# A change to a kernel

A Trainium2 kernel in raw Bass for eight cores. Each change is traced through the code before it is run; then its result is given, and at the end why.

## The inputs

From the reference program:

~~~python
kernel_name = 'mk_sandwich_d1_jaxref_1024_8283ee'
def setup_inputs(seed: int = 0):
    np.random.seed(seed)
    _w = jnp.asarray
    def _L0_attn_setup():
        import jax, jax.numpy as jnp
        import numpy as np
        D_MODEL = 1024
        N_HEADS = 16
        HEAD_DIM = 64
        WINDOW = 512
        ROPE_BASE = 10000.0
        def _rope_tables(L, hd, dtype):
            inv_freq = 1.0 / ROPE_BASE ** (jnp.arange(0, hd, 2, dtype=jnp.float32) / hd)
            freqs = jnp.arange(L, dtype=jnp.float32)[:, None] * inv_freq[None, :]
            cos = jnp.repeat(jnp.cos(freqs), 2, axis=-1).astype(dtype)
            sin = jnp.repeat(jnp.sin(freqs), 2, axis=-1).astype(dtype)
            return (cos, sin)
        def _rotate_half(x):
            x1 = x[..., ::2]
            x2 = x[..., 1::2]
            return jnp.stack((-x2, x1), axis=-1).reshape(x.shape)
        key = jax.random.key(seed)
        k1, k2, k3 = jax.random.split(key, 3)
        x = jax.random.normal(k1, (1, 4096, D_MODEL), jnp.float32)
        w_qkv = jax.random.normal(k2, (D_MODEL, 3 * D_MODEL), jnp.float32) * 0.02
        w_out = jax.random.normal(k3, (D_MODEL, D_MODEL), jnp.float32) * 0.02
        return {'x': x, 'w_qkv': w_qkv, 'w_out': w_out}
    _L0_attn_in = _L0_attn_setup()
    def _L0_ffn_setup():
        import jax, jax.numpy as jnp
        import numpy as np
        DIM = 1024
        def _reference_tuple_inner(x, W_r, W_k, W_v, mu_r, mu_k):
            B, T, C = x.shape
            x_prev = jnp.concatenate([jnp.zeros((B, 1, C), x.dtype), x[:, :-1, :]], axis=1)
            xr = mu_r * x + (1.0 - mu_r) * x_prev
            xk = mu_k * x + (1.0 - mu_k) * x_prev
            r = jax.nn.sigmoid(jnp.einsum('btc,dc->btd', xr, W_r))
            k = jnp.einsum('btc,dc->btd', xk, W_k)
            k_act = jnp.square(jax.nn.relu(k))
            out = r * jnp.einsum('btc,dc->btd', k_act, W_v)
            new_state = x[:, -1, :]
            return (out, new_state)
        key = jax.random.key(seed)
        ks = jax.random.split(key, 6)
        B, T, C = (8, 2048, DIM)
        x = jax.random.normal(ks[0], (B, T, C), dtype=jnp.float32)
        s = 1.0 / np.sqrt(C)
        W_r = jax.random.uniform(ks[1], (C, C), jnp.float32, -s, s)
        W_k = jax.random.uniform(ks[2], (C, C), jnp.float32, -s, s)
        W_v = jax.random.uniform(ks[3], (C, C), jnp.float32, -s, s)
        mu_r = jax.random.uniform(ks[4], (C,), jnp.float32)
        mu_k = jax.random.uniform(ks[5], (C,), jnp.float32)
        return {'x': x, 'W_r': W_r, 'W_k': W_k, 'W_v': W_v, 'mu_r': mu_r, 'mu_k': mu_k}
    _L0_ffn_in = _L0_ffn_setup()
    _d = {
        "L0_attn_x": _L0_attn_in["x"],
        "L0_attn_w_qkv": _L0_attn_in["w_qkv"],
        "L0_attn_w_out": _L0_attn_in["w_out"],
        "L0_ffn_W_r": _L0_ffn_in["W_r"],
        "L0_ffn_W_k": _L0_ffn_in["W_k"],
        "L0_ffn_W_v": _L0_ffn_in["W_v"],
        "L0_ffn_mu_r": _L0_ffn_in["mu_r"],
        "L0_ffn_mu_k": _L0_ffn_in["mu_k"],
    }
    _x0 = _d["L0_attn_x"]
    _d["L0_attn_x"] = jax.random.normal(jax.random.fold_in(jax.random.key(seed), 1), (4, 4096, 1024), dtype=_x0.dtype)
    del _x0
    return _d
~~~

## The kernel

This version passes the check below. Parts that the changes do not touch are left out, as marked.

~~~python
import numpy as np
import ml_dtypes
import concourse.bass as bass
import concourse.mybir as mybir
from concourse.bass_utils import run_bass_kernel_spmd
from contextlib import ExitStack
F32 = mybir.dt.float32
BF16 = mybir.dt.bfloat16
AF = mybir.ActivationFunctionType
ALU = mybir.AluOpType
AX = mybir.AxisListType
bfloat16 = ml_dtypes.bfloat16
D = 1024
NH = 16
HD = 64
EXT = 2560
NT = 20
QT0 = 3
# ... lines 19 to 24 left out
RV = 6
PR = 4
TS = 16
LATE = 18
SEMS = (
# ... lines 30 to 32 left out
    "mv1", "rstd1", "xln", "mm", "free0", "free1", "free2", "free3", "free4", "free5", "free6", "free7", "nat",
# ... lines 34 to 36 left out
)
MM_SLOT = {"x": -3, "k0": 1, "k1": 2, "q0": 3, "kt": 6, "q1": 6, "v0": 8, "qt": 9, "v1": 11, "ot": 40, "w0": 42, "w1":
    46}
STEP_SLOT = {"xload": -15, "tabload": -24, "stats1": -8, "rstd1": -7, "norm1": -6, "stats2a": 43, "stats2b": 48, "rstd2":
# ... lines 41 to 59 stand in the diff
EX_LAG = 3
PT_LAG = 4
AV_LAG = 10
FK0 = 319
# ... lines 64 to 66 left out
UNITS = [("fk", 0), ("fk", 1), ("fk", 2), ("fk", 3), ("fk", 4), ("fk", 5), ("fk", 6), ("fk", 7), ("fr", 0), ("fr", 1),
         ("fr", 2), ("fr", 3), ("fv", 0), ("fv", 1), ("fr", 4), ("fr", 5), ("fv", 2), ("fv", 3), ("fv", 4),
# ... lines 69 to 79 left out
DIF_LEAD = 3
RMIX_LAG = 5
SMIX_LAG = 5
OUT_LAG = {"ff": 2, "rstd4": 2, "nb4": 2, "t2": 5, "ob": 6, "store": 6, "res": -2}
# ... lines 84 to 90 stand in the diff
SPLIT = 640
HEAD_END = 59
N_FIRST = -30
def slot_table():
    table = {}
# ... lines 96 to 107 stand in the diff
    for t in range(4, 8):
        table[("mask", TS * t + MASK_OFF)] = t
    for i in range(5):
        for what, off in EARLY_SLOT.items():
            table[(what, TS * (QT0 + i) + off)] = i
    for i in range(5, 17):
        sup, o = divmod(i - 1, 4)
        for what, off in ITEM_SLOT.items():
            table[(what, ITEM0[sup] + ITEM_STEP[sup] * o + off)] = i
# ... lines 117 to 126 left out
    for sup in range(4):
        for i, (kind, j) in enumerate(UNITS):
# ... lines 129 to 132 left out
            table[(kind, n)] = 8 * sup + j
            if kind == "fv":
                table[("ff", n + OUT_LAG["ff"])] = 8 * sup + j
                if j % 2 == 1:
                    g = 4 * sup + j // 2
                    for what in ("rstd4", "nb4", "t2", "ob", "store", "res"):
                        lag = LAST_OB[g] if what == "ob" and g in LAST_OB else OUT_LAG[what]
                        table[(what, n + lag)] = g
# ... lines 141 to 148 stand in the diff
AT = slot_table()
N_LAST = max(max(n for what, n in AT), TS * (NT - 1) + S_OFF + 15 + AV_LAG + MX_LAG) + 1
# ... lines 151 to 176 stand in the diff
                else:
                    bank = (6, 7, 0, 2, 4)[count % 5] if n < ALL_SLOT else (6, 7, 0, 2, 4, 1, 3, 5)[count % 8]
                table[(kind, t)] = (len(table), bank, uses.get(bank, 0))
                uses[bank] = uses.get(bank, 0) + 1
                count += 1
    return table
MMI = mm_units()
def rope_units():
    table = {}
    for n in range(N_FIRST, N_LAST):
        for i, kind in enumerate(("k0", "k1", "q0", "q1")):
# ... lines 188 to 192 left out
def mm_no(kind, t):
    return MMI[(kind, t)][0] + 1
# ... lines 195 to 206 left out
    for before in range(no - 1, max(no - 5, -1), -1):
# ... lines 208 to 216 left out
    return evict_no(QT0 + t, h // 2) if no >= AV_LAG and h in (11, 13, 15) else None
def rope_no(t, i):
    return ROPE[(t, i)]
# ... lines 220 to 226 stand in the diff
    d_wv = nc.dram_tensor("wv", [D, D], F32, kind="ExternalInput").ap()
    d_tabs = nc.dram_tensor("tabs", [128, EXT], F32, kind="ExternalInput").ap()
    d_mus = nc.dram_tensor("mus", [128, 16], F32, kind="ExternalInput").ap()
    d_consts = nc.dram_tensor("consts", [128, 8], F32, kind="ExternalInput").ap()
    d_ident = nc.dram_tensor("ident", [128, 128], BF16, kind="ExternalInput").ap()
    d_mq = nc.dram_tensor("mq", [128, 5 * 640], BF16, kind="ExternalInput").ap()
    d_out = nc.dram_tensor("out", [OUT_T, D], F32, kind="ExternalOutput").ap()
    d_wff = nc.dram_tensor("wff", [3, D, D], BF16, kind="Internal").ap()
    d_spill = nc.dram_tensor("x2spill", [NQ * 128, D], F32, kind="Internal").ap()
    es = ExitStack()
    S = {n: es.enter_context(nc.semaphore(n)) for n in SEMS}
# ... lines 238 to 244 left out
    with es:
        consts = es.enter_context(nc.sbuf_tensor("sb_consts", [128, 8], F32))
        mus = es.enter_context(nc.sbuf_tensor("sb_mus", [128, 16], F32))
        ident = es.enter_context(nc.sbuf_tensor("sb_ident", [128, 128], BF16))
        wbig = es.enter_context(nc.sbuf_tensor("wbig", [128, 24 * 1024], BF16))
        CE = consts[:, 2:3]
# ... lines 251 to 256 stand in the diff
            wout_b = sb("wout_b", [128, 8 * 1024], BF16)
            kT = sb("kT", [128, 8 * R * 128], BF16)
            v_nat = sb("v_nat", [128, RV * 1024], BF16)
# ... lines 260 to 264 left out
            kqnat = sb("kqnat", [128, 2048], BF16)
# ... lines 266 to 269 left out
            Pn = sb("Pn", [128, PR * 1280], BF16)
            PT = sb("PT", [128, PR * 1280], BF16)
# ... lines 272 to 288 left out
            tmpA = tmpAB[:, 0:1024]
            tmpB = tmpAB[:, 1024:2048]
            knat = kqnat[:, 0:1024]
            qnat = kqnat[:, 1024:2048]
            qE = qEO[:, 0:2048]
            qO = qEO[:, 2048:4096]
# ... lines 295 to 306 left out
            def empty_sem(kind, t):
                return S["free%d" % MMI[(kind, t)][1]]
            def empty_cnt(kind, t):
                return MMI[(kind, t)][2] + 1
            def wait_bank(pe, kind, t):
                bank, uses = MMI[(kind, t)][1:]
                if uses > 0:
                    pe.wait_ge(S["free%d" % bank], uses)
                if bank < 6 and uses == HEAD_USES.get(bank, 0):
                    pe.wait_ge(S["mx"], NQ * 16)
                    if bank % 2 == 1:
                        pe.wait_ge(S["oev"], NQ * 3)
            def wait_head(pe, bank):
                if HEAD_USES.get(bank, 0) > 0:
                    pe.wait_ge(S["free%d" % bank], HEAD_USES[bank])
# ... lines 322 to 345 left out
            def xlt_part(t, lo, n):
                if t < 2:
                    return t1h[:, t * 1024 + lo:t * 1024 + lo + n]
# ... lines 349 to 354 stand in the diff
                pieces = []
                for kb in range(5):
                    if t == QT0 and kb == 0:
                        continue
                    col = base + kb * 128
# ... lines 360 to 367 left out
            def x2_tile(i):
                if i < 5:
                    return x_tile(i + QT0)
                if i < 9:
                    home = (tmpAB, tmpAB, xb, xb)[i - 5]
                    j = (i - 5) % 2
                else:
                    j = (i - 9) % 3 - 1
                    home = xb if j < 0 else tmpAB
# ... lines 377 to 388 left out
            def inputs_turned(eng, sup):
                if sup == 0:
                    eng.wait_ge(empty_sem("tx", 4), empty_cnt("tx", 4))
# ... lines 392 to 403 left out
            def sync_program(sync):
                for dst, src in ((consts, d_consts), (ident, d_ident), (mus, d_mus)):
                    sync.dma_start(out=dst[:], in_=src).then_inc(S["setup"], 16)
                for n in range(N_FIRST, N_LAST):
                    at = head_at(n, PT_LAG)
                    if at is not None and at[1] % 2 == 1:
                        pr = pair_no(at[0], at[1] // 2)
                        sync.wait_ge(S["ex"], 2 * pr + 2)
                        if pr >= PR:
                            sync.wait_ge(S["av"], pr - PR + 1)
                        b = (pr % PR) * 1280
                        sync.dma_start_transpose(out=bass.AP(PT, b, [[PR * 1280, 128], [128, 10], [1, 128]]),
                                                 in_=Pn[:, b:b + 1280]).then_inc(ptsem(pr), 16)
                    t = tile_at(n, "xload")
# ... lines 418 to 437 left out
                    t = tile_at(n, "tabload")
                    if t is not None:
                        if t >= 4:
                            done = "k1" if t - 4 < QT0 else "q1"
                            sync.wait_ge(empty_sem(done, t - 4), empty_cnt(done, t - 4))
# ... lines 443 to 448 left out
                    for m, (what, last, cast) in enumerate((("wfk", "k1", "castk"), ("wfr", "q1", "castr"),
                                                            ("wfv", "v1", "castv"))):
                        c = tile_at(n, what)
                        if c is not None:
                            if c == 0:
                                sync.wait_ge(S[cast], 128)
                                sync.wait_ge(S["mm"], mm_no(last, NT - 1))
# ... lines 456 to 476 left out
                    if i is not None:
# ... lines 478 to 480 left out
                        if o == 0 and sup == 2:
                            sync.wait_ge(S["mm"], mm_no("fk", 7))
# ... lines 483 to 501 left out
                    if g is not None:
# ... lines 503 to 506 left out
                        lo = SPLIT if g == 15 else 0
                        written(sync, g)
                        sync.dma_start(out=d_out[g * 128:(g + 1) * 128, lo:1024], in_=res_tile(g)[:, lo:1024]).then_inc(
                            S["store%d" % (g % 6)], 16)
                for g in range(10, 16):
                    sync.wait_ge(S["store%d" % (g % 6)], 16 * (g // 6 + 1) + (16 if g == 15 else 0))
            def transposes(pe, kind, t, src, base):
                col = 2 * mm_col(kind, t)
                for c in range(8):
# ... lines 516 to 565 stand in the diff
                    pe.wait_ge(empty_sem("kt", t), empty_cnt("kt", t))
                    pe.wait_ge(empty_sem("qt", t), empty_cnt("qt", t))
                wait_scores_read(pe, no)
                p, odd = divmod(h, 2)
                qq = qO if odd else qE
# ... lines 571 to 576 left out
            def weighted(pe, t, p):
                pr = pair_no(t, p)
                first_kb = 1 if t == QT0 else 0
                pe.wait_ge(ptsem(pr), 16 * (pr // PR + 1))
                if p == 0:
                    pe.wait_ge(empty_sem("v1", t), empty_cnt("v1", t))
                wait_scores_read(pe, 2 * pr + 1 + AV_LAG)
                for odd in range(2):
                    h = 2 * p + odd
                    col = weighted_col(t, p) + odd * 64
                    for kb in range(first_kb, 5):
                        pc = (pr % PR) * 1280 + (odd * 5 + kb) * 128
                        vc = ((t - 4 + kb) % RV) * 1024 + h * 64
                        last = pe.matmul(PSf[:, col:col + 64], PT[:, pc:pc + 128], v_nat[:, vc:vc + 64],
                                         start=(kb == first_kb), stop=(kb == 4))
                last.then_inc(S["av"], 1)
            def tensor_program(pe):
                pe.wait_ge(S["setup"], 48)
                for n in range(N_FIRST, N_LAST):
                    t = tile_at(n, "x")
# ... lines 597 to 647 stand in the diff
                        pe.wait_ge(S["oev"], evict_no(t, 7) + 1)
                        transposes(pe, "ot", t, onat, 0)
                    for h, kind in enumerate(("w0", "w1")):
# ... lines 651 to 657 stand in the diff
                            for c in range(8):
                                last = pe.matmul(PSf[:, col:col + 512], oTs[:, c * 128:(c + 1) * 128],
                                                 wout_b[:, c * 1024 + h * 512:c * 1024 + h * 512 + 512],
                                                 start=(c == 0), stop=(c == 7))
                            last.then_inc(S["mm"], 1)
                    at = head_at(n, AV_LAG)
                    if at is not None and at[1] % 2 == 1:
                        weighted(pe, at[0], at[1] // 2)
                    at = head_at(n, 0)
                    if at is not None:
                        scores(pe, *at)
                    i = tile_at(n, "tx")
                    if i is not None:
                        wait_bank(pe, "tx", i)
# ... lines 672 to 676 left out
                        last.then_inc(S["mm"], 1)
                    u = tile_at(n, "fk")
                    if u is not None:
# ... lines 680 to 686 left out
                        wait_bank(pe, "fk", u)
# ... lines 688 to 691 left out
                        last.then_inc(S["mm"], 1)
                    u = tile_at(n, "fr")
                    if u is not None:
# ... lines 695 to 700 left out
                        wait_bank(pe, "fr", u)
# ... lines 702 to 706 left out
                        last.then_inc(S["mm"], 1)
                    u = tile_at(n, "fv")
                    if u is not None:
# ... lines 710 to 713 left out
                        if j == 0:
                            pe.wait_ge(empty_sem("fk", sup * 8 + 7), empty_cnt("fk", sup * 8 + 7))
                        wait_bank(pe, "fv", u)
# ... lines 717 to 720 left out
                        last.then_inc(S["mm"], 1)
            def rope(ve, kind, t, i):
                no = rope_no(t, i)
                base = mm_col(kind, t)
                toff = (no % 2) * 512
# ... lines 726 to 728 left out
                ve.wait_ge(S["mm"], mm_no(kind, t))
# ... lines 730 to 732 left out
                ve.tensor_tensor(bass.AP(tmpAB, 1024 + toff, [[2048, 128], [64, 8], [32, 2], [1, 32]]),
                                 bass.AP(PS, base + 32, [[4096, 128], [64, 8], [-32, 2], [1, 32]]),
                                 bass.AP(tabs, tb + 64, [[512, 128], [0, 8], [32, 2], [1, 32]]),
                                 ALU.mult).then_inc(empty_sem(kind, t), 1)
            def row_max(ve, t, h):
                no = head_no(t, h)
                lo = 128 if t == QT0 else 0
# ... lines 740 to 748 left out
                dst = (no % 4) * 640
# ... lines 750 to 753 left out
            def attended(ve, t, p):
                pr = pair_no(t, p)
                ve.wait_ge(S["av"], pr + 1)
                if p == 5:
# ... lines 758 to 760 left out
                    ve.wait_ge(S["mm"], mm_no("ot", t - 1) if t > QT0 else mm_no("v1", 2))
# ... lines 762 to 778 left out
            def norm3(ve, i):
                ve.wait_ge(S["rstd3"], i + 1)
                if i >= 1:
                    ve.wait_ge(S["mm"], mm_no("tx", i - 1))
                ve.tensor_scalar(xl2_part(i, 0, 1024), x2_tile(i), stat2(st3, i, 12, 1),
                                 stat2(st3, i, 14, 1), ALU.subtract, ALU.mult).then_inc(S["xl2"], 1)
            def mix_chunk(ve, u):
                sup, c = divmod(u, 8)
                cur = x2_home[sup]
                if c == 0:
                    inputs_turned(ve, sup)
                    if sup == 1:
                        ve.wait_ge(S["av"], NQ * 8)
                        for pr in range(NQ * 8 - PR, NQ * 8):
                            ve.wait_ge(ptsem(pr), 16 * (pr // PR + 1))
                    if sup >= 2:
                        ve.wait_ge(S["mm"], mm_no("fr", (sup - 2) * 8 + 7))
# ... lines 796 to 807 left out
            def scaled_difference(sc, u):
                sup, c = divmod(u, 8)
                if u == 8:
                    sc.wait_ge(S["mix0"], 32)
                    sc.wait_ge(empty_sem("q1", NT - 1), empty_cnt("q1", NT - 1))
# ... lines 813 to 817 left out
            def difference(gp, u):
                sup, c = divmod(u, 8)
                cur = x2_home[sup]
                if c == 0:
# ... lines 822 to 824 left out
                    if sup >= 2:
                        gp.wait_ge(S["mm"], mm_no("fr", (sup - 2) * 8 + 7))
# ... lines 827 to 833 left out
            def pool_mix(gp, v):
# ... lines 835 to 837 left out
                if step == 0:
                    gp.wait_ge(S["dif"], c + 1)
                    if c == 0:
                        gp.wait_ge(S["mm"], mm_no("tx", 4))
# ... lines 842 to 850 left out
                else:
                    gp.tensor_tensor(d, mixf[:], xp, ALU.add).then_inc(S["mix0"], 1)
                    if c == 7:
                        gp.wait_ge(S["mix0"], 32)
                        gp.tensor_copy(bass.AP(x2T, 15, [[8448, 128], [528, 8], [1, 1]]),
                                       bass.AP(x2T, 527, [[8448, 128], [528, 8], [1, 1]])).then_inc(S["mix0"], 1)
            def outputs(eng, g):
                lo = SPLIT if g == 15 else 0
# ... lines 859 to 863 left out
            def ff_out(ve, u):
                g, h = divmod(u, 2)
                col = mm_col("fv", u)
                ve.wait_ge(S["mm"], mm_no("fv", u))
                ve.wait_ge(empty_sem("fr", u), empty_cnt("fr", u))
# ... lines 869 to 873 left out
                ve.tensor_tensor(ffb[:, fo:fo + 512], PSf[:, col:col + 512],
                                 rb[:, (u % 4) * 512:(u % 4) * 512 + 512], ALU.mult).then_inc(empty_sem("fv", u), 1)
                ve.drain()
                ve.bn_stats(stat2(st4, g, 6 * h, 6), ffb[:, fo:fo + 512])
                if h == 1:
                    ve.drain()
# ... lines 880 to 888 stand in the diff
                    at = head_at(n, AV_LAG + MX_LAG)
                    if at is not None and at[1] in (11, 13, 15):
                        attended(ve, at[0], at[1] // 2)
                    for i, kind in ((0, "k0"), (1, "k1"), (2, "q0"), (3, "q1")):
# ... lines 893 to 897 left out
                    t = tile_at(n, "stats1")
# ... lines 899 to 904 left out
                    t = tile_at(n, "norm1")
                    if t is not None:
                        ve.wait_ge(S["rstd1"], t + 1)
                        if t >= 2:
                            ve.wait_ge(S["mm"], mm_no("x", t - 2))
# ... lines 910 to 912 left out
                    if t is not None:
                        ve.wait_ge(empty_sem("w0", t), empty_cnt("w0", t))
                        ve.bn_stats(stat(st2, t, 0, 6), t1[:, 0:512])
                    t = tile_at(n, "stats2b")
                    if t is not None:
                        ve.wait_ge(empty_sem("w1", t), empty_cnt("w1", t))
# ... lines 919 to 952 left out
            def exps(sc, t, h):
                no = head_no(t, h)
                pr = no // 2
                lo = 128 if t == QT0 else 0
                sc.wait_ge(S["mx"], no + 1)
                if no == 0:
                    sc.wait_ge(S["pzero"], 1)
                if h % 2 == 0 and pr >= PR:
                    sc.wait_ge(ptsem(pr), 16 * (pr // PR))
                if h == 0 and t >= QT0 + 2:
                    sc.wait_ge(S["oev"], evict_no(t - 2, 7) + 1)
                src = (no % 4) * 640
                dst = (pr % PR) * 1280 + (h % 2) * 640
# ... lines 966 to 968 left out
            def x2T_out(sc, i):
                col = 2 * mm_col("tx", i)
                sc.wait_ge(S["mm"], mm_no("tx", i))
                src = PSb[:, col:col + 1024].rearrange("p (c f) -> p c f", c=8)
                if i == 0:
                    dst = bass.AP(x2T, 15, [[8448, 128], [528, 8], [1, 1]])
                    src = src[:, :, 127:128]
                else:
                    dst = bass.AP(x2T, 16 + (i - 1) * 128, [[8448, 128], [528, 8], [1, 128]])
                sc.activation(dst, src, AF.Copy).then_inc(empty_sem("tx", i), 1)
            def kact_out(sc, u):
                sup, j = divmod(u, 8)
                col = mm_col("fk", u)
                sc.wait_ge(S["mm"], mm_no("fk", u))
                sc.activation(PSf[:, col:col + 512], PSf[:, col:col + 512], AF.Relu).then_inc(S["relu"], 1)
                sc.wait_ge(S["relu"], u + 1)
                if sup > 0 and j == 0:
                    sc.wait_ge(S["mm"], mm_no("fv", sup * 8 - 1))
                sc.activation(kaT[:, j * 512:(j + 1) * 512], PSf[:, col:col + 512],
                              AF.Square).then_inc(empty_sem("fk", u), 1)
            def sig_out(sc, u):
                col = mm_col("fr", u)
                r = rb[:, (u % 4) * 512:(u % 4) * 512 + 512]
                sc.wait_ge(S["mm"], mm_no("fr", u))
                if u == 0:
                    sc.wait_ge(S["mx"], NQ * 16)
                if u >= 4:
                    sc.wait_ge(empty_sem("fv", u - 4), empty_cnt("fv", u - 4))
                sc.activation(r, PSf[:, col:col + 512], AF.Sigmoid).then_inc(empty_sem("fr", u), 1)
            def scalar_program(sc):
                sc.wait_ge(S["setup"], 48)
                for n in range(N_FIRST, N_LAST):
                    at = head_at(n, EX_LAG)
# ... lines 1002 to 1004 left out
                    if t is not None:
                        col = 2 * mm_col("x", t)
                        sc.wait_ge(S["mm"], mm_no("x", t))
                        sc.activation(xlt_part(t, 0, 1024), PSb[:, col:col + 1024],
                                      AF.Copy).then_inc(empty_sem("x", t), 1)
                    t = tile_at(n, "kt")
                    if t is not None:
                        col = 2 * mm_col("kt", t)
                        sc.wait_ge(S["mm"], mm_no("kt", t))
                        sc.activation(bass.AP(kT, (t % R) * 128, [[8 * R * 128, 128], [R * 128, 8], [1, 128]]),
                                      PSb[:, col:col + 1024].rearrange("p (c f) -> p c f", c=8),
                                      AF.Copy).then_inc(empty_sem("kt", t), 1)
                    for h, kind in enumerate(("v0", "v1")):
                        t = tile_at(n, kind)
                        if t is not None:
                            col = mm_col(kind, t)
                            vc = (t % RV) * 1024 + h * 512
                            sc.wait_ge(S["mm"], mm_no(kind, t))
                            if h == 0 and t - RV >= QT0 - 4 and t >= RV and t - RV + 4 >= QT0:
                                sc.wait_ge(S["av"], pair_no(min(t - RV + 4, NT - 1), 7) + 1)
                            sc.activation(v_nat[:, vc:vc + 512], PSf[:, col:col + 512],
                                          AF.Copy).then_inc(empty_sem(kind, t), 1)
                    t = tile_at(n, "qt")
                    if t is not None:
                        col = 2 * mm_col("qt", t)
                        par = (t % 2) * 1024
                        sc.wait_ge(S["mm"], mm_no("qt", t))
                        sc.activation(qE[0:64, par:par + 1024], PSb[0:64, col:col + 1024], AF.Copy)
                        sc.activation(qO[64:128, par:par + 1024], PSb[64:128, col:col + 1024],
                                      AF.Copy).then_inc(empty_sem("qt", t), 1)
                    t = tile_at(n, "ot")
                    if t is not None:
                        col = 2 * mm_col("ot", t)
                        sc.wait_ge(S["mm"], mm_no("ot", t))
                        sc.activation(oTs[:], PSb[:, col:col + 1024], AF.Copy).then_inc(empty_sem("ot", t), 1)
                    for h, kind in enumerate(("w0", "w1")):
                        t = tile_at(n, kind)
                        if t is not None:
                            col = mm_col(kind, t)
                            sc.wait_ge(S["mm"], mm_no(kind, t))
                            if t > QT0 and h == 0:
                                sc.wait_ge(S["x2"], t - QT0)
                            sc.activation(t1[:, h * 512:h * 512 + 512], PSf[:, col:col + 512],
                                          AF.Copy).then_inc(empty_sem(kind, t), 1)
# ... lines 1049 to 1051 left out
                    u = tile_at(n, "fk")
                    if u is not None:
                        kact_out(sc, u)
                    u = tile_at(n, "fr")
                    if u is not None:
                        sig_out(sc, u)
                    i = tile_at(n, "tx")
# ... lines 1059 to 1061 left out
                    if i is not None and i >= 5:
# ... lines 1063 to 1065 left out
                        else:
                            sc.wait_ge(S["mm"], mm_no("qt", NT - 1))
                        sc.activation(xl2_part(i, 0, 1024), x2_tile(i), AF.Identity, bias=stat2(st3, i, 15, 1),
                                      scale=stat2(st3, i, 14, 1)).then_inc(S["xl2"], 1)
                    t = tile_at(n, "rstd1")
# ... lines 1071 to 1097 left out
                gp.tensor_scalar(tab[:, 14:15], tab[:, 13:14], EPS, 1.0, ALU.add, ALU.mult)
                gp.drain()
                gp.tensor_tensor(tab[:, 14:15], tab[:, 14:15], CH, ALU.pow).then_inc(S[done], 1)
                gp.drain()
# ... lines 1102 to 1134 stand in the diff
                        if t < LATE:
                            gp.wait_ge(S["rstd2"], t - QT0 + 1)
                        else:
                            gp.wait_ge(S["mv2"], t - QT0 + 1)
# ... lines 1139 to 1154 left out
                    if v is not None:
                        pool_mix(gp, v)
                    t = tile_at(n, "add2")
# ... lines 1158 to 1163 stand in the diff
                        gp.dma_start(out=d_wff[m, r * 128:(r + 1) * 128, :],
                                     in_=(d_wk, d_wr, d_wv)[m][r * 128:(r + 1) * 128, :]).then_inc(
                            S[("castk", "castr", "castv")[m]], 16)
# ... lines 1167 to 1189 left out
def _prep_shared(inputs):
    w_qkv = np.ascontiguousarray(inputs["L0_attn_w_qkv"], dtype=np.float32)
    perm = np.zeros(D, dtype=np.int64)
    for h in range(NH):
        base = h * HD
        perm[base:base + 32] = base + np.arange(0, HD, 2)
        perm[base + 32:base + 64] = base + np.arange(1, HD, 2)
# ... lines 1197 to 1203 stand in the diff
    wvf = np.ascontiguousarray(inputs["L0_ffn_W_v"].T, dtype=np.float32)
    mus = np.zeros((128, 16), np.float32)
    mus[:, 0:8] = inputs["L0_ffn_mu_r"].astype(np.float32).reshape(8, 128).T
    mus[:, 8:16] = inputs["L0_ffn_mu_k"].astype(np.float32).reshape(8, 128).T
    ident = np.eye(128, dtype=bfloat16)
    return dict(wqkv=wqkv_p, wout=wout, wr=wr, wk=wkf, wv=wvf, mus=mus, ident=ident)
def _consts_for(half):
    consts = np.zeros((128, 8), np.float32)
# ... lines 1212 to 1214 left out
def _tabs_for(pos):
    p = np.maximum(pos, 0).astype(np.float64)
    inv_freq = 1.0 / 10000.0 ** (np.arange(0, HD, 2, dtype=np.float64) / HD)
    fr = p[:, None] * inv_freq[None, :]
# ... lines 1219 to 1242 left out
def kernel(L0_attn_x, L0_attn_w_qkv, L0_attn_w_out, L0_ffn_W_r, L0_ffn_W_k,
           L0_ffn_W_v, L0_ffn_mu_r, L0_ffn_mu_k):
    inputs = dict(L0_attn_x=np.asarray(L0_attn_x), L0_attn_w_qkv=np.asarray(L0_attn_w_qkv),
# ... lines 1246 to 1255 left out
    for core in range(8):
        b, half = core // 2, core % 2
# ... lines 1258 to 1273 left out
    for core in range(8):
        b, half = core // 2, core % 2
        out[b, half * 2048:(half + 1) * 2048] = res.results[core]["out"]
    return out
~~~

## The check

Each version is built for the chip and then run in the instruction-level simulator with its race detector on. The run must end, and the outputs must be finite and agree with the reference within bounds. A version can fail by a data race, a semaphore race, a deadlock, NaN or inf, wrong values, a read of memory that it has not written, or a refusal by the build. The simulator fills memory that was never written with NaN and refuses most reads of bytes that still belong to an earlier tile. The race detector takes semaphore waits and drains, with what follows from them, as order. Queue order serves between TensorE's matmuls and transposes, except in the row-tile case below; on another engine it does not order a compute instruction's write after an earlier compute instruction's read, whatever the distance. It also counts as data races, when nothing orders them, two engines on one PSUM bank and 32-partition quadrant, reads included; two matmuls from different row tiles of one tiling mode into one bank and quadrant; and two Pool instructions in which different Q7 cores both read or both write the same 16 partitions, the cores being counted from each operand's start partition. A wait on an engine's compute instruction covers its earlier compute instructions. Most reads of SBUF or PSUM bytes last written under another tensor's name are refused, padding included.

## Change 1, to the kernel above

~~~diff
--- before.py
+++ after.py
@@ -41,19 +41,17 @@
     48, "nb2": 48, "apply2": 50, "add2": 52, "spill": 58}
 HEAD_SLOT = {
     0: {"xload": -30, "tabload": -27, "stats1": -14, "rstd1": -11, "norm1": -11, "x": -9,
-        "kt": 32, "v0": 62, "v1": 64},
+        "k0": 24, "k1": 28, "kt": 32, "v0": 62, "v1": 66},
     1: {"xload": -29, "tabload": -19, "stats1": -12, "rstd1": -9, "norm1": -9, "x": -5,
-        "kt": 34, "v0": 65, "v1": 65},
+        "k0": 25, "k1": 29, "kt": 33, "v0": 63, "v1": 67},
     2: {"xload": -23, "tabload": -26, "stats1": -10, "rstd1": -8, "norm1": -3, "x": -3,
-        "kt": 36, "v0": 66, "v1": 66},
+        "k0": 26, "k1": 30, "kt": 36, "v0": 64, "v1": 68},
     3: {"xload": -22, "tabload": -21, "stats1": -8, "rstd1": -5, "norm1": 0, "x": 0,
-        "k0": 31, "k1": 35, "kt": 40, "qt": 45, "v0": 67, "v1": 68},
-    4: {"xload": -16, "tabload": 34, "stats1": 30, "rstd1": 30, "norm1": 33, "x": 38,
-        "k0": 41, "k1": 42, "kt": 56, "q0": 45, "q1": 46, "qt": 58},
+        "k0": 27, "k1": 31, "kt": 37, "q0": 35, "q1": 42, "qt": 46, "v0": 65, "v1": 69},
+    4: {"xload": -16, "tabload": 34, "stats1": 30, "rstd1": 33, "norm1": 33, "x": 38,
+        "k0": 40, "k1": 43, "kt": 70, "q0": 45, "q1": 48, "qt": 73},
 }
-KG = 27
-QG = 37
-V0_SLOT = {"0": 59, "1": 60, "2": 62, "3": 64}
+HEAD_HALF = (24, 28)
 S_OFF = 12
 MX_LAG = 1
 PAIRED = 5
@@ -84,7 +82,9 @@
 LAST_OB = {13: 4, 14: 4}
 WF_SLOT = {"wfk": 307, "wfr": 327, "wfv": 328}
 WF_STEP = 1
-CAST0 = 80
+WOUT0 = 64
+WOUT_STEP = 3
+CAST0 = 96
 CAST_STEP = 8
 FULL_SLOT = 335
 ALL_SLOT = 346
@@ -96,12 +96,6 @@
     for t in range(NT):
         steps = {} if t < QT0 else {w: TS * t + off for w, off in {**MM_SLOT, **STEP_SLOT}.items()}
         steps.update(HEAD_SLOT.get(t, {}))
-        if t < 3:
-            steps.update({"k0": KG + t, "k1": KG + t})
-        elif t == 3:
-            steps.update({"q0": QG, "q1": QG})
-        if t == 0:
-            steps.update({"v0": V0_SLOT["3"], "v1": V0_SLOT["3"]})
         for what, n in steps.items():
             assert (what, n) not in table
             table[(what, n)] = t
@@ -141,8 +135,8 @@
     for what, n in WF_SLOT.items():
         for c in range(4):
             table[(what, n + WF_STEP * c)] = c
-    for c in range(4):
-        table[("vc", V0_SLOT[str(c)])] = c
+    for c in range(8):
+        table[("wout", WOUT0 + WOUT_STEP * c)] = c
     for i in range(24):
         table[("cast", CAST0 + CAST_STEP * i)] = i
     return table
@@ -151,26 +145,16 @@
 def tile_at(n, what):
     return AT.get((what, n))
 HEAD_USES = {}
-MM_ORDER = ("x", "k0", "k1", "q0", "kt", "q1", "vc", "v0", "qt", "v1", "ot", "w0", "w1", "tx", "fk", "fr", "fv")
+MM_ORDER = ("x", "k0", "k1", "q0", "kt", "q1", "v0", "qt", "v1", "ot", "w0", "w1", "tx", "fk", "fr", "fv")
 def mm_units():
-    table, uses, open_uses, count = {}, {}, {}, 0
+    table, uses, count = {}, {}, 0
     HEAD_USES.clear()
     for n in range(N_FIRST, N_LAST):
         for kind in MM_ORDER:
             t = tile_at(n, kind)
             if t is not None:
-                if kind == "vc":
-                    if t == 0:
-                        for bank in (4, 5):
-                            open_uses[bank] = uses.get(bank, 0)
-                            uses[bank] = HEAD_USES[bank] = uses.get(bank, 0) + 1
-                    continue
-                if t == 0 and kind in ("v0", "v1"):
-                    bank = 4 if kind == "v0" else 5
-                    table[(kind, t)] = (len(table), bank, open_uses[bank])
-                    continue
                 if n < HEAD_END:
-                    bank = (6, 7, 0, 1, 2, 3, 4, 5)[count % (6 if open_uses else 8)]
+                    bank = (6, 7, 0, 1, 2, 3, 4, 5)[count % 8]
                     HEAD_USES[bank] = uses.get(bank, 0) + 1
                 elif n < FULL_SLOT:
                     bank = 6 + count % 2
@@ -220,7 +204,7 @@
 def build_nc():
     nc = bass.Bass("TRN2", target_bir_lowering=False)
     d_x = nc.dram_tensor("x_ext", [EXT, D], F32, kind="ExternalInput").ap()
-    d_wqkv = nc.dram_tensor("wqkv", [D, 3 * D], F32, kind="ExternalInput").ap()
+    d_wqkv = nc.dram_tensor("wqkv", [12 * 128, 2048], F32, kind="ExternalInput").ap()
     d_wout = nc.dram_tensor("wout", [D, D], F32, kind="ExternalInput").ap()
     d_wr = nc.dram_tensor("wr", [D, D], F32, kind="ExternalInput").ap()
     d_wk = nc.dram_tensor("wk", [D, D], F32, kind="ExternalInput").ap()
@@ -251,6 +235,9 @@
         CH = consts[:, 3:4]
         def wslice(base, c, lo, n):
             return wbig[:, base * 8192 + c * 1024 + lo:base * 8192 + c * 1024 + lo + n]
+        def half_slice(base, c, half):
+            at = base * 8192 + half * 4096 + c * 512
+            return wbig[:, at:at + 512]
         with ExitStack() as p1:
             def sb(name, shape, dt):
                 return p1.enter_context(nc.sbuf_tensor(name, shape, dt))
@@ -349,6 +336,12 @@
                 if t < 4:
                     return (onat if t == 2 else oTs)[:, lo:lo + n]
                 return xlt[:, (t % 2) * 1024 + lo:(t % 2) * 1024 + lo + n]
+            def key_home(t):
+                if t in (2, 3):
+                    return PT, (t - 2) * 1024
+                return kqnat, 1024 if t == 1 else 0
+            def query_home(t):
+                return (PT, 2048) if t == QT0 else (kqnat, 1024)
             def stat(tab, t, k, n):
                 return tab[:, (t % 2) * 16 + k:(t % 2) * 16 + k + n]
             def s_pieces(t, base):
@@ -516,50 +509,43 @@
                     last = pe.transpose(PSb[:, col + c * 128:col + (c + 1) * 128],
                                         src[:, base + c * 128:base + (c + 1) * 128], ident[:])
                 last.then_inc(S["mm"], 1)
-            def product(pe, kind, t, base, lo):
+            def product(pe, kind, t, base, half):
                 col = mm_col(kind, t)
                 for c in range(8):
                     last = pe.matmul(PSf[:, col:col + 512], xlt_part(t, c * 128, 128),
-                                     wslice(base, c, lo, 512), start=(c == 0), stop=(c == 7))
+                                     half_slice(base, c, half), start=(c == 0), stop=(c == 7))
                 last.then_inc(S["mm"], 1)
             def inputs(pe, t):
                 wait_bank(pe, "x", t)
                 pe.wait_ge(S["xln"], t + 1)
                 transposes(pe, "x", t, xln, (t % 2) * 1024)
-            def partial(pe, kind, t, base, lo, cc):
+            def partial(pe, kind, t, base, half, part):
                 col = mm_col(kind, t)
-                for c in (2 * cc, 2 * cc + 1):
+                for c in range(4 * part, 4 * part + 4):
                     last = pe.matmul(PSf[:, col:col + 512], xlt_part(t, c * 128, 128),
-                                     wslice(base, c, lo, 512), start=(c == 0), stop=(c == 7))
-                if cc == 3:
+                                     half_slice(base, c, half), start=(c == 0), stop=(c == 7))
+                if part == 1:
                     last.then_inc(S["mm"], 1)
-            def head_keys(pe):
-                for cc in range(4):
-                    pe.wait_ge(S["wk%d" % cc], 16)
-                    for t in range(3):
-                        if cc == 0:
-                            wait_bank(pe, "k0", t)
-                            wait_bank(pe, "k1", t)
+            def head_keys(pe, half):
+                kind = "k%d" % half
+                for part in range(2):
+                    pe.wait_ge(S["wk%d" % (2 * half + part)], 16)
+                    for t in range(4):
+                        if part == 0:
+                            if half == 0 and t == 3:
+                                inputs(pe, 3)
+                            wait_bank(pe, kind, t)
                             pe.wait_ge(empty_sem("x", t), empty_cnt("x", t))
-                        partial(pe, "k0", t, 1, 0, cc)
-                        partial(pe, "k1", t, 1, 512, cc)
-                    if cc == 1:
-                        inputs(pe, 3)
-            def head_queries(pe):
-                for cc in range(4):
-                    pe.wait_ge(S["wq%d" % cc], 16)
-                    if cc == 0:
-                        wait_bank(pe, "q0", QT0)
-                        wait_bank(pe, "q1", QT0)
-                    partial(pe, "q0", QT0, 0, 0, cc)
-                    partial(pe, "q1", QT0, 0, 512, cc)
-            def head_values(pe, cc):
-                pe.wait_ge(S["wv%d" % cc], 16)
-                if cc == 0:
-                    wait_bank(pe, "v0", 0)
-                    wait_bank(pe, "v1", 0)
-                partial(pe, "v0", 0, 2, 0, cc)
-                partial(pe, "v1", 0, 2, 512, cc)
+                        partial(pe, kind, t, 1, half, part)
+            def head_queries(pe, half):
+                kind = "q%d" % half
+                wait_bank(pe, kind, QT0)
+                for part in range(2):
+                    pe.wait_ge(S["wq%d" % (2 * half + part)], 16)
+                    partial(pe, kind, QT0, 0, half, part)
+            def value_weights(pe, half):
+                pe.wait_ge(S["wv%d" % (2 * half)], 16)
+                pe.wait_ge(S["wv%d" % (2 * half + 1)], 16)
             def scores(pe, t, h):
                 no = head_no(t, h)
                 if h == 0:
@@ -597,51 +583,54 @@
                     if t is not None and t != 3:
                         inputs(pe, t)
                     t = tile_at(n, "k0")
-                    if t is not None:
-                        if t == 0:
-                            head_keys(pe)
-                        elif t > 2:
-                            wait_bank(pe, "k0", t)
-                            pe.wait_ge(empty_sem("x", t), empty_cnt("x", t))
-                            product(pe, "k0", t, 1, 0)
+                    if t == 0:
+                        head_keys(pe, 0)
+                    if t is not None and t > QT0:
+                        wait_bank(pe, "k0", t)
+                        pe.wait_ge(empty_sem("x", t), empty_cnt("x", t))
+                        product(pe, "k0", t, 1, 0)
                     t = tile_at(n, "k1")
-                    if t is not None and t > 2:
+                    if t == 0:
+                        head_keys(pe, 1)
+                    if t is not None and t > QT0:
                         wait_bank(pe, "k1", t)
-                        product(pe, "k1", t, 1, 512)
+                        product(pe, "k1", t, 1, 1)
                     t = tile_at(n, "q0")
-                    if t is not None:
-                        if t == QT0:
-                            head_queries(pe)
-                        else:
-                            wait_bank(pe, "q0", t)
-                            product(pe, "q0", t, 0, 0)
+                    if t == QT0:
+                        head_queries(pe, 0)
+                    elif t is not None:
+                        wait_bank(pe, "q0", t)
+                        product(pe, "q0", t, 0, 0)
                     t = tile_at(n, "kt")
                     if t is not None:
                         wait_bank(pe, "kt", t)
                         pe.wait_ge(S["nat"], rope_no(t, 1) + 1)
-                        transposes(pe, "kt", t, qnat if t == 1 else knat, 0)
+                        transposes(pe, "kt", t, *key_home(t))
                     t = tile_at(n, "q1")
-                    if t is not None and t > QT0:
+                    if t == QT0:
+                        head_queries(pe, 1)
+                    elif t is not None:
                         wait_bank(pe, "q1", t)
-                        product(pe, "q1", t, 0, 512)
-                    c = tile_at(n, "vc")
-                    if c is not None:
-                        head_values(pe, c)
+                        product(pe, "q1", t, 0, 1)
                     t = tile_at(n, "v0")
-                    if t is not None and t > 0:
+                    if t is not None:
+                        if t == 0:
+                            value_weights(pe, 0)
                         wait_bank(pe, "v0", t)
                         product(pe, "v0", t, 2, 0)
                     t = tile_at(n, "qt")
                     if t is not None:
                         if t == QT0:
-                            pe.wait_ge(S["consts_on"], 1)
+                            pe.wait_ge(S["consts_on"], 2)
                         wait_bank(pe, "qt", t)
                         pe.wait_ge(S["nat"], rope_no(t, 3) + 1)
-                        transposes(pe, "qt", t, qnat, 0)
+                        transposes(pe, "qt", t, *query_home(t))
                     t = tile_at(n, "v1")
-                    if t is not None and t > 0:
+                    if t is not None:
+                        if t == 0:
+                            value_weights(pe, 1)
                         wait_bank(pe, "v1", t)
-                        product(pe, "v1", t, 2, 512)
+                        product(pe, "v1", t, 2, 1)
                     t = tile_at(n, "ot")
                     if t is not None:
                         wait_bank(pe, "ot", t)
@@ -651,7 +640,7 @@
                         t = tile_at(n, kind)
                         if t is not None:
                             if t == QT0:
-                                pe.wait_ge(S["wo"], 64)
+                                pe.wait_ge(S["wo"], 128)
                             wait_bank(pe, kind, t)
                             pe.wait_ge(empty_sem("ot", t), empty_cnt("ot", t))
                             col = mm_col(kind, t)
@@ -880,9 +869,6 @@
                     ve.bn_aggr(stat2(st4, g, 12, 2), stat2(st4, g, 0, 12)).then_inc(S["mv4"], 1)
             def vector_program(ve):
                 for n in range(N_FIRST, N_LAST):
-                    if n == 0:
-                        ve.memset(qE[64:128, :], 0.0)
-                        ve.memset(qO[0:64, :], 0.0).then_inc(S["consts_on"], 1)
                     at = head_at(n, MX_LAG)
                     if at is not None:
                         row_max(ve, *at)
@@ -1102,33 +1088,38 @@
             def scaled_mean(gp, tab, done):
                 gp.tensor_scalar(tab[:, 15:16], tab[:, 12:13], tab[:, 14:15], -1.0, ALU.mult, ALU.mult).then_inc(
                     S[done], 1)
-            def weight_load(gp, dst, src, sem, chunks=True):
+            def weight_load(gp, m, sem):
                 for c in range(4):
-                    gp.dma_start(out=dst[:, 2 * c:2 * c + 2, :], in_=src[:, 2 * c:2 * c + 2, :]).then_inc(
-                        S[sem + str(c) if chunks else sem], 16)
+                    at = (1, 0, 2)[m] * 8192 + c * 2048
+                    src = (1, 0, 2)[m] * 4 + c
+                    gp.dma_start(out=wbig[:, at:at + 2048], in_=d_wqkv[src * 128:(src + 1) * 128, :]).then_inc(
+                        S[sem + str(c)], 16)
+            def out_weight_load(gp, c):
+                gp.dma_start(out=wout_b[:, c * 1024:(c + 1) * 1024],
+                             in_=d_wout[c * 128:(c + 1) * 128, :]).then_inc(S["wo"], 16)
             def gpsimd_program(gp):
-                big = wbig.ap().rearrange("p (m c f) -> p m c f", m=3, c=8)
-                qkv = d_wqkv.rearrange("(c p) (m f) -> p m c f", p=128, m=3)
+                gp.memset(qE[64:128, :], 0.0).then_inc(S["consts_on"], 1)
+                gp.memset(qO[0:64, :], 0.0).then_inc(S["consts_on"], 1)
+                gp.wait_ge(S["consts_on"], 2)
+                gp.memset(bass.AP(Pn, 0, [[PR * 1280, 128], [640, 2 * PR], [1, 128]]), 0.0).then_inc(S["pzero"], 1)
                 gp.wait_ge(S["x1"], 16)
-                weight_load(gp, big[:, 1], qkv[:, 1], "wk")
-                weight_load(gp, big[:, 0], qkv[:, 0], "wq")
-                weight_load(gp, big[:, 2], qkv[:, 2], "wv")
-                weight_load(gp, wout_b.ap().rearrange("p (c f) -> p c f", c=8),
-                            d_wout.rearrange("(c p) f -> p c f", p=128), "wo", False)
-                gp.memset(bass.AP(Pn, 0, [[PR * 1280, 128], [640, 2 * PR], [1, 128]]), 0.0).then_inc(S["pzero"], 1)
+                weight_load(gp, 0, "wk")
+                weight_load(gp, 1, "wq")
+                weight_load(gp, 2, "wv")
                 for n in range(N_FIRST, N_LAST):
                     for i, kind in ((0, "k0"), (1, "k1"), (2, "q0"), (3, "q1")):
                         t = tile_at(n, kind)
                         if t is not None:
                             no = rope_no(t, i)
                             toff = (no % 2) * 512
-                            dst = knat if i < 2 and t != 1 else qnat
+                            home, at = key_home(t) if i < 2 else query_home(t)
+                            lo = at + (i % 2) * 512
                             gp.wait_ge(empty_sem(kind, t), empty_cnt(kind, t))
-                            if i == 0 and t > 1:
-                                gp.wait_ge(S["mm"], mm_no("kt", 0 if t == 2 else t - 1))
-                            if i == 2:
-                                gp.wait_ge(S["mm"], mm_no("qt", t - 1) if t > QT0 else mm_no("kt", 1))
-                            gp.tensor_tensor(dst[:, (i % 2) * 512:(i % 2) * 512 + 512], tmpA[:, toff:toff + 512],
+                            if i == 0 and t > QT0:
+                                gp.wait_ge(S["mm"], mm_no("kt", 0 if t == 4 else t - 1))
+                            if i == 2 and t > QT0:
+                                gp.wait_ge(S["mm"], mm_no("kt", 1) if t == 4 else mm_no("qt", t - 1))
+                            gp.tensor_tensor(home[:, lo:lo + 512], tmpA[:, toff:toff + 512],
                                              tmpB[:, toff:toff + 512], ALU.add).then_inc(S["nat"], 1)
                     t = tile_at(n, "nb2")
                     if t is not None:
@@ -1158,6 +1149,9 @@
                     if t is not None:
                         gp.wait_ge(S["t1n"], t - QT0 + 1)
                         gp.tensor_tensor(x_tile(t), x_tile(t), t1[:], ALU.add).then_inc(S["x2"], 1)
+                    c = tile_at(n, "wout")
+                    if c is not None:
+                        out_weight_load(gp, c)
                     i = tile_at(n, "cast")
                     if i is not None:
                         m, r = divmod(i, 8)
@@ -1197,7 +1191,8 @@
     wq = w_qkv[:, 0:D][:, perm]
     wk = w_qkv[:, D:2 * D][:, perm]
     wv = w_qkv[:, 2 * D:3 * D]
-    wqkv_p = np.ascontiguousarray(np.concatenate([wq, wk, wv], axis=1))
+    wqkv_p = np.concatenate([wq, wk, wv], axis=1).reshape(2, 4, 128, 3, 2, 512)
+    wqkv_p = np.ascontiguousarray(wqkv_p.transpose(3, 4, 0, 2, 1, 5)).reshape(12 * 128, 2048)
     wout = np.ascontiguousarray(inputs["L0_attn_w_out"], dtype=np.float32)
     wr = np.ascontiguousarray(inputs["L0_ffn_W_r"].T, dtype=np.float32)
     wkf = np.ascontiguousarray(inputs["L0_ffn_W_k"].T, dtype=np.float32)
~~~

### Trace

1. Hunks, in order.
 - `HEAD_SLOT`: k0/k1 for tiles 0..3 now at 24..31, kt 32,33,36,37,70, q0 35/45, q1 42/48, qt 46/73, v0 62..65, v1 66..69; `KG`, `QG`, `V0_SLOT` go.
 - Constants: `WOUT0`/`WOUT_STEP` added, `CAST0` 80→96.
 - `slot_table`, `mm_units`: special steps and the `vc` pseudo-unit with open banks 4, 5 go; "wout" added.
 - `d_wqkv` becomes [1536, 2048]; `half_slice` addresses wbig by halves.
 - `key_home`, `query_home`: PT holds natural keys of tiles 2, 3 and queries of tile 3.
 - PE: `product`, `partial`, `head_keys`, `head_queries`, `value_weights`; `consts_on` wait 1→2, `wo` wait 64→128.
 - Vector: memsets of qE/qO leave.
 - Pool: memsets, weight loads, rope sums with new waits, `out_weight_load`.
 - Host: wqkv permuted.

2. Table keys. `assert (what, n) not in table` needs distinct slots per kind. k0: 24,25,26,27,40, then 81 for tile 5. k1: 28..31,43,82. q0: 35,45,83. q1: 42,48,86. kt: 32,33,36,37,70,86. v0: 62..65, then 72 and 88 by `MM_SLOT`. v1: 66..69,75,91. qt: 46,73,89. rstd1: -11,-9,-8,-5,33. All are distinct.

3. Weight layout. Rows split as (part 2, cc 4, p 128), columns as (m 3, half 2, f 512). The transpose `(3, 4, 0, 2, 1, 5)` gives (m, half, part, p, cc, f), so block m*4 + 2*half + part, row p, column cc*512+f. `weight_load` for keys (m=0) takes block 4+c and writes wbig at 8192+c*2048. `half_slice(1, c, half)` reads 8192+half*4096+c*512; half 1, chunk 5 is 8192+4096+2560, inside load 3 (offset 6144..8191 of the base). `partial` part 1 waits `wk3` for it. Queries (base 0, block 0) and values (base 2, block 8) agree. The last value row is 12*128, the tensor's size. fp32 to bf16 is a cast, issued from GpSimd, which the Trainium skill's DMA page requires.

4. PE order against `mm` numbers. Numbering by slot: x0..x3 are 1..4, k0 tiles 0..3 are 5..8, k1 are 9..12, kt0 13, kt1 14, q0_3 15, kt2 16, kt3 17, x4 18, k0_4 19, q1_3 20, k1_4 21, q0_4 22, qt3 23, q1_4 24. Does x3 increment at its number, being run inside `head_keys`? `inputs(pe, 3)` runs in part 0 of half 0; k0 increments occur only `if part == 1`. So x3 is still the fourth, and the four k0 follow in tile order. The four k1 run together at slot 28, in tile order; the rest runs at its slot, in `MM_ORDER` order.

5. Banks. With (6,7,0,1,2,3,4,5): x0..x3 on 6,7,0,1; k0 on 2,3,4,5; k1 on 6,7,0,1; kt0 2, kt1 3, q0_3 4, kt2 5, kt3 6, x4 7, k0_4 0, q1_3 1, k1_4 2, q0_4 3, qt3 4, q1_4 5. The four open k0 groups sit in four banks, so no `start` clears another's bits; x3's transposes between them use bank 1. Each reuse waits: k1_3 on bank 1 needs free1≥1 (x3 copied), kt3 on bank 6 needs free6≥2 (x0, k1_0). `HEAD_USES` is 3 for banks 0..5, all uses below it during the head, so the late `mx` wait is not hit early. Values alternate 6 and 7 from slot 62, each waiting for the copy two units back.

6. Could the head deadlock? x3 needs xln 4, which Vector's norm1 at slot 0 gives after x1. kt0 needs nat≥5: rope numbers are k0 0..3, k1 4..7, and Pool adds in the same order. x4 at 38 needs norm1_4 (Vector slot 33) and rstd1. If ScalarE computes rstd1 after its slot-33 kt copy, that copy needs nat≥6, from rope k1_1 at Vector slot 29. No cycle. Table load 4 waits for k1_0's rope, an earlier slot; rope k0_4 at 40 uses it later.

7. kqnat reuse. Tile 0 keys are at 0, tile 1 at 1024. Pool's k0_4 waits `mm_no("kt", 0)`, q0_4 waits `mm_no("kt", 1)`; k0_5 waits kt4 (slot 70) and q0_5 waits qt4 (73). The second halves follow those waits on Pool. Every rewrite is ordered after its read.

8. PT sharing. Keys of tile 2 use columns 0..1023, tile 3 1024..2047, queries 2048..3071; pair DMAs 0, 1, 2 write 0..1279, 1280..2559, 2560..3839 and for pr < 4 wait only `ex`. Is there order after PE reads and Pool writes? DMA 0 waits ex≥2; `exps` waits `mx` no+1; the row maximum is taken from scores, although its own wait line is left out; `scores` at h=0 waits empty kt3 and qt3, copied after PE's transposes, themselves after nat≥8 and nat≥11. kt2 precedes kt3 on PE. So the DMA follows both. `weighted` reads kb≥1 for tile 3, all inside the 1280 columns just landed. Name and dtype stay PT, BF16.

9. Activation homes kept longer. Tiles 0, 1 in t1h, 2 in onat, 3 in oTs are read until v1_3 at 69. onat's writer waits `mm_no("v1", 2)` for tile 3, a later number than v0_2. oTs is rewritten after mm ot3 at 88, and t1 after mm w0 at 90. xlt is rewritten for tile 6 after its x transposes at 93, past v1_4 at 75.

10. Pool memsets. qE[64:128] is done by cores 0..3 counted from partition 64, while the 128-partition Pn memset puts cores 4..7 there: different cores on the same partitions. `gp.wait_ge(S["consts_on"], 2)` stands between them. qO[0:64] touches other partitions. ScalarE writes qE[0:64] and qO[64:128], disjoint from the zeros; PE waits consts_on 2 before qt3, and scores follow. `exps` waits pzero. Only two increments exist on the printed lines, so the value is exact.

11. Value weights: v0_0 waits wv0, wv1, v1_0 waits wv2, wv3. Heads of tile 3 start at 60, and weighted pair 0 at 71 waits empty v1_3 (69), after all four tiles' values. kt4 at 70 and qt4 at 73 precede scores of tile 4 at 76.

12. wout: eight loads at 64..85, 16 each, 128 in all; w0_3 at 90 waits exactly that total, so partial completions cannot pass it. Each is a [128,1024] row block, matching `c * 1024 + h * 512`. Casts now end at 280, before 307, where `S[cast], 128` is waited.

13. Late banks shift because two more units are counted. `wait_bank` follows the same table; transitions at 335 and 346 may pair units differently, and the unit slots there are left out, so a tight reuse cannot be fully excluded.

14. Weighing: no fault is found. The riskiest new access is the pair DMA over PT's natural keys, closed by `sync.wait_ge(S["ex"], 2 * pr + 2)` through the scores' kt and qt waits. The forecast is a pass, with residual doubt on unseen lines and the late bank rotation.

Verdict before the run: it passes the check (chance of passing: 82 in 100).

### Result

The version passed the check. It also gave the right result on a Trainium2 chip.

## Why change 1 passed

A near version failed with a data race:

~~~text
RaceCondition: Serialization hazard (Pool instruction with Q7 core 0 writing SBUF partitions 64-79 then Pool instruction with Q7 core 4 writing SBUF partitions 64-79): the earlier instruction is Pool instruction #5 and engine Pool is only synchronized with Pool instructions through #4 when the current instruction issues; two Q7 cores both reading, or both writing, the same 16 SBUF partitions at the same time can corrupt data and hang the Pool engine (seen on trn2 hardware). Make the Pool engine wait for the earlier instruction's completion before it issues the current one.
Earlier instruction:
[cut]
~~~

From that version to this one:

~~~diff
--- before.py
+++ after.py
@@ -622,5 +622,5 @@
                     if t is not None:
                         if t == QT0:
-                            pe.wait_ge(S["consts_on"], 1)
+                            pe.wait_ge(S["consts_on"], 2)
                         wait_bank(pe, "qt", t)
                         pe.wait_ge(S["nat"], rope_no(t, 3) + 1)
@@ -1099,6 +1099,7 @@
                              in_=d_wout[c * 128:(c + 1) * 128, :]).then_inc(S["wo"], 16)
             def gpsimd_program(gp):
-                gp.memset(qE[64:128, :], 0.0)
+                gp.memset(qE[64:128, :], 0.0).then_inc(S["consts_on"], 1)
                 gp.memset(qO[0:64, :], 0.0).then_inc(S["consts_on"], 1)
+                gp.wait_ge(S["consts_on"], 2)
                 gp.memset(bass.AP(Pn, 0, [[PR * 1280, 128], [640, 2 * PR], [1, 128]]), 0.0).then_inc(S["pzero"], 1)
                 gp.wait_ge(S["x1"], 16)
~~~

The change moves the zeroing of `qE` and `qO` from the Vector engine to Pool, directly before a third memset over all 128 partitions of `Pn`. The easiest place to break is between these Pool instructions. Cores are counted from the operand's start partition, a settled fact that the message bears out. `gp.memset(qE[64:128, :], 0.0)` therefore puts cores 0..3 on partitions 64..127, and the `Pn` memset, starting at 0, puts cores 4..7 there. The Trainium skill's GPSIMD page states that consecutive Pool instructions are not a barrier between cores.

Here both small memsets increment `consts_on`, and `gp.wait_ge(S["consts_on"], 2)` holds Pool until both are complete. The near version lacks that wait and the increment on the `qE` memset. Its message reports core 0, then core 4, writing partitions 64-79. The message's instruction names are cut, but the pair follows from the code: of the two Pool memsets ahead of the added wait only the `qE` memset starts at partition 64, and the `Pn` memset is the first one after it. The `qO` memset is no partner: it starts at 0, so cores 0..3 stay on their own partitions 0..63.

The second increment also changes the total, so the PE wait before the first query transposes becomes `pe.wait_ge(S["consts_on"], 2)`. The simulator pass and the correct chip run are separate results.

The trace in hindsight. The forecast was right. Step 10 decided it: it counted cores 0..3 for `qE` and 4..7 for `Pn` on partitions 64..127 and closed the overlap with the `consts_on` wait, the line the near version lacks. One clause of step 5 is false, without effect on the verdict: not each value waits for the copy two units back, since v0 of tiles 0 and 1 wait for the copies of kt3 and x4, eight units back. Step 14 ranked the `PT` sharing as riskiest instead; steps 4 and 8 and the rest of step 5 recount correctly, with q1 of tile 3 as rope number 10 and three head uses on each of banks 0..5. Step 8 rested on the left-out wait of `row_max`, and step 13 on left-out unit slots; both said so. The pass settles these doubts for this version in the checker: no race on `PT`, and no bad pairing of late banks.

To carry over. When memsets or other compute instructions with different start partitions are placed together on Pool, count the Q7 cores from each start partition and look for a completion wait wherever two different cores write the same 16 partitions.
